# A change to a kernel

A Trainium2 kernel in raw Bass. Each change is traced through the code before it is run; then its result is given, and at the end why.

## The inputs

From the reference program:

~~~python
kernel_name = 'mk_gnn_resnorm_d4_gnn_r32_ba1c04'
~~~

The reference program's inputs, by name, type and shape:

~~~text
x: float32 [3125, 16]
src: int32 [103125]
dst: int32 [103125]
edge_attr_16: float32 [103125, 16]
edge_attr_4: float32 [103125, 4]
edge_type_8: int32 [103125]
edge_type_90: int32 [103125]
edge_weight1: float32 [103125, 1]
node_vec1: float32 [3125, 1]
L0_gnn_eps1: float32 []
L0_gnn_w1a: float32 [16, 16]
L0_gnn_b1a: float32 [16]
L0_gnn_w1b: float32 [16, 16]
L0_gnn_b1b: float32 [16]
L0_gnn_eps2: float32 []
L0_gnn_w2a: float32 [16, 16]
L0_gnn_b2a: float32 [16]
L0_gnn_w2b: float32 [16, 16]
L0_gnn_b2b: float32 [16]
L1_gnn_emb_w: float32 [16, 128]
L1_gnn_emb_b: float32 [128]
L1_gnn_edge_w1: float32 [4, 260, 128]
L1_gnn_edge_b1: float32 [4, 128]
L1_gnn_edge_w2: float32 [4, 128, 128]
L1_gnn_edge_b2: float32 [4, 128]
L1_gnn_node_w1: float32 [4, 256, 128]
L1_gnn_node_b1: float32 [4, 128]
L1_gnn_node_w2: float32 [4, 128, 128]
L1_gnn_node_b2: float32 [4, 128]
L1_gnn_out_w: float32 [128, 16]
L1_gnn_out_b: float32 [16]
L2_gnn_Ws: float32 [16, 16]
L2_gnn_Wa: float32 [1, 48]
L2_gnn_weight: float32 [30, 16, 16]
L2_gnn_w_comp: float32 [90, 30]
L3_gnn_W1: float32 [8, 16, 32]
L3_gnn_root1: float32 [16, 32]
L3_gnn_b1: float32 [32]
L3_gnn_W2: float32 [8, 32, 16]
L3_gnn_root2: float32 [32, 16]
L3_gnn_b2: float32 [16]
~~~

## The kernel

This version passes the check below. Parts that the changes do not touch are left out, as marked.

~~~python
from contextlib import ExitStack
import concourse.bass as bass
from concourse import mybir
from concourse.bass import IndirectOffsetOnAxis
F32 = mybir.dt.float32
I32 = mybir.dt.int32
BF16 = mybir.dt.bfloat16
ALU = mybir.AluOpType
ACT = mybir.ActivationFunctionType
AX = mybir.AxisListType
P = 128
N, FIN = 3125, 16
E = 103125
NB = -(-N // P)
# ... lines 15 to 30 left out
T = -(-E // (P * 8)) * 8
FULL = E // T
TAIL = E - FULL * T
W = 8
HID, L = 128, 4
NREL, NBAS, NTYPE = 90, 30, 8
J = 4
Q = T // J
KS = 32
# ... lines 40 to 49 left out
def gnn_kernel(nc, a, out):
    with ExitStack() as ctx:
        def sb(name, shape, dt=F32, st=None):
            return (st or ctx).enter_context(nc.sbuf_tensor(name, shape, dt))
        def dram(name, shape, dt=F32):
            return nc.dram_tensor(name, shape, dt, kind="Internal").ap()
        def sem(name):
            return ctx.enter_context(nc.semaphore(name))
# ... lines 58 to 71 left out
        v_chain, a_chain, p_chain = Chain("v_chain"), Chain("a_chain"), Chain("p_chain")
        sp_dma, pool_dma, act_dma = Chain("sp_dma"), Chain("pool_dma"), Chain("act_dma")
# ... lines 74 to 78 left out
        list_s = dram("list_by_src", [P * NT + T, W])
# ... lines 80 to 86 left out
        meet_at = dram("meet_at", [4, NIP], I32)
        meet_l2 = dram("meet_l2", [NIP // G, 2 * G], I32)
# ... lines 89 to 95 left out
        iota8 = sb("iota8", [P, NTYPE])
        x = sb("x", [P, NB, FIN])
        nodev = sb("nodev", [P, NB])
# ... lines 99 to 102 left out
        nrm_d = sb("nrm_d", [P, NB, NTYPE])
        nothing = sb("nothing", [P, 512], BF16)
        a_rows = sb("a_rows", [P, 2, FIN])
        a_cols = sb("a_cols", [FIN, 3])
        ps = ctx.enter_context(nc.psum_tensor("ps", [P, 8 * 512], F32))
        banks = [ps[:, 512 * i:512 * (i + 1)] for i in range(8)]
        def by_edge(dst, src, lo=0, hi=T):
            pairs, full16 = [], FULL // 16 * 16
            for p0, p1 in ((0, full16), (full16, FULL)):
                v = src[p0 * T:p1 * T]
                v = v.rearrange("(p t) -> p t", t=T) if len(src.shape) == 1 else v.rearrange("(p t) k -> p t k", t=T)
                pairs.append((dst[p0:p1], v[:, lo:hi]))
            n = min(hi, TAIL) - lo
            if n > 0:
                v = src[FULL * T + lo:FULL * T + lo + n]
# ... lines 118 to 130 stand in the diff
                    p_chain(pool, pool.memset(ident[:, :], 0.0))
                    p_chain(pool, pool.affine_select(out=ident[:, :], in_=ident[:, :], compare_op=ALU.not_equal,
                                                     fill=1.0, base=0, pattern=[[-1, P]], channel_multiplier=1))
                    kw = dict(allow_small_or_imprecise_dtypes=True)
                    p_chain(pool, pool.iota(iota_row[:, :], [[1, P]], base=0, channel_multiplier=0, **kw))
                    p_chain(pool, pool.iota(iota_p[:, :], [[0, 1]], base=0, channel_multiplier=1, **kw))
# ... lines 137 to 161 stand in the diff
                    v_chain(dve, dve.tensor_copy(a_rows[:, :, :], banks[0][:, 0:32].rearrange("p (k i) -> p k i", k=2)))
                    v_chain(dve, dve.tensor_copy(a_cols[:, :], banks[1][0:FIN, 0:3]))
                @block.tensor
                def _(pe):
                    pe.wait_ge(to_pe.sem, b_pe + 1)
                    pe.matmul(banks[0][:, 0:16], wab[:, 0, :], ws[:, :], start=True, stop=True)
                    pe.matmul(banks[0][:, 16:32], wab[:, 1, :], ws[:, :], start=True, stop=True)
                    pe.matmul(banks[1][0:FIN, 0:3], ws[:, :], wa[:, :], start=True, stop=True).then_inc(from_pe.sem, 1)
        n_b = sb("n_b", [P, NB])
        at_b = sb("at_b", [P, NB])
        nxt = sb("nxt", [P, 1])
        same = sb("same", [P, P])
        before = sb("before", [P, P])
        lower = sb("lower", [P, P])
        tri = sb("tri", [P, P])
        mine = sb("mine", [P, J, NB])
        with ExitStack() as st:
            rec = sb("rec", [P, T, W], F32, st)
            sbf = sb("sbf", [P, T], BF16, st)
# ... lines 181 to 193 stand in the diff
                padt = sb("padt", [P, NT // 8, W], F32, sa)
                iota_dump = sb("iota_dump", [P, T], F32, sa)
                s_row = sb("s_row", [P, P], F32, sa)
# ... lines 197 to 254 stand in the diff
                        v_chain(dve, dve.tensor_copy(p_int[:, 0:1], iota_p[:, :]))
                        v_chain(dve, dve.tensor_scalar(p_int[:, 1:2], p_int[:, 0:1], KS - 1, None, ALU.bitwise_and))
                        v_chain(dve, dve.tensor_scalar(p_int[:, 2:3], p_int[:, 0:1], KS.bit_length() - 1, None, ALU.arith_shift_right))
                        v_chain(dve, dve.tensor_copy(s_col[:, 0:2], p_int[:, 1:3]))
                        v_chain(dve, dve.tensor_scalar(s_col[:, 2:3], s_col[:, 1:2], 0.0, None, ALU.is_equal))
                        dve.wait_ge(s_rows, 1)
                        v_chain(dve, dve.tensor_scalar(same[:, :], s_row[:, :], s_col[:, 0:1], None, ALU.is_equal))
                        v_chain(dve, dve.tensor_scalar(before[:, :], j_row[:, :], s_col[:, 1:2], None, ALU.is_gt))
# ... lines 263 to 288 stand in the diff
            off = sb("off", [P, NB], F32, st)
            tot = sb("tot", [P, 2], F32, st)
            toti = sb("toti", [P, 1], I32, st)
            oht = sb("oht_p", [P, 2, 2 * P], F32, st)
            ohtb = sb("ohtb_p", [P, 2, 2 * P], BF16, st)
            apart = sb("apart", [P, 2, 2, J, P], BF16, st)
            eqm = sb("eqm", [P, 2, 2 * J, P], BF16, st)
            starts = sb("starts", [P, 2, 2, J, NB], F32, st)
            picked = sb("picked", [P, 2 * J, NB], F32, st)
            posf = sb("posf", [P, 2 * J], F32, st)
            posi = sb("posi", [P, 3, 2 * J], I32, st)
# ... lines 300 to 306 stand in the diff
            scattered = [sem("scattered0"), sem("scattered1")]
            upto_ex = upto[:, 0:NB * Q].rearrange("p (d q) -> p d q", d=NB)
            upto_in = upto[:, 1:1 + NB * Q].rearrange("p (d q) -> p d q", d=NB)
            ohd_f = ohd[:, :, :, :].rearrange("p q j d -> p (q j) d")
            HQ = Q // 2
            QB = 20
            CB = [(q, min(QB, Q - q)) for q in range(0, Q, QB)]
            NBT = Q // 2
            def batches(eng, step):
# ... lines 316 to 322 left out
            with nc.Block() as block:
                @block.gpsimd
                def _(pool):
                    def scatter(b, h, i, more):
                        pool.wait_ge(ring_ready, b + 1)
                        pool_gate(pool)
                        for c in range(2 * J):
                            pool.indirect_dma_start(list_s[:, :], IndirectOffsetOnAxis(ap=rpos[:, h, c:c + 1], axis=0),
                                                    ring[:, h, c, :], None).then_inc(scattered[h], 16)
                    batches(pool, scatter)
                    for h in range(2):
                        pool.wait_ge(scattered[h], (NBT + 1 - h) // 2 * 2 * J * 16)
                @block.tensor
                def _(pe):
                    for b, (q0, nq) in enumerate(CB):
                        if b >= 2:
                            pe.wait_ge(s_evd, 2 * (b - 1))
                            pe.wait_ge(s_eva, 2 * (b - 1))
# ... lines 341 to 347 stand in the diff
                                          ohd[:, q, :, :].rearrange("p j d -> p (j d)"), start=True, stop=True)
                        m.then_inc(s_cnt, 1)
                    pe.wait_ge(s_sum, 1)
                    pe.matmul(banks[5][:, 0:NB], same[:, :], cnt[:, :], start=True, stop=True)
                    pe.matmul(banks[5][:, NB:2 * NB], before[:, :], cnt[:, :], start=True, stop=True).then_inc(s_two, 1)
                    pe.wait_ge(s_sum, 2)
                    pe.matmul(banks[6][:, 0:1], lower[:, :], tot[:, 0:1], start=True, stop=True).then_inc(s_two, 1)
                    def turn(b, h):
                        if not isinstance(b, int) or b >= 2:
                            pe.wait_ge(r_cp, b - 1)
                        for i in range(2):
                            m = pe.transpose(banks[7 * h][:, 0:P].bitcast(BF16)[:, i * P:(i + 1) * P],
                                             ohs[:, bass.ds(2 * b + i, 1), :, :].rearrange("p q j s -> p (q j s)"), identb[:, :])
# ... lines 361 to 369 left out
                    def pairs(b, h):
# ... lines 371 to 373 left out
                        for i in range(2):
                            r = banks[5 + h][:, i * J * NB:(i + 1) * J * NB]
                            pe.matmul(r, oht[:, h, i * P:(i + 1) * P], starts[:, h, i, :, :].rearrange("p j d -> p (j d)"), start=True, stop=False)
                            for j in range(J):
                                m = pe.matmul(r[:, j * NB:(j + 1) * NB], eqm[:, h, i * J + j, :],
                                              ohd_f[:, bass.ds((2 * b + i) * J + j, 1), :].rearrange("p q d -> p (q d)"),
                                              start=False, stop=(j == J - 1))
# ... lines 381 to 391 left out
                def count_of(b, j):
                    q0, nq = CB[b]
                    n = -(-nq // 5)
                    src = ps[KS * j:KS * (j + 1), 2048 * (b % 2):2048 * (b % 2) + 512 * n].rearrange("p (k c) -> p k c", c=512)
                    w = min(5, nq)
                    src = src[:, :, 0:w * J * NB].rearrange("p k (q j d) -> p k q j d", q=w, j=J)[:, :, :, j, :].rearrange("p k q d -> p d k q")
                    return upto_in[KS * j:KS * (j + 1), :, q0:q0 + nq].rearrange("p d (k q) -> p d k q", k=n), src
                @block.scalar
                def _(act):
                    for b in range(len(CB)):
                        act.wait_ge(s_cnt, b + 1)
                        for j in (2, 3):
                            d, v = count_of(b, j)
                            act.activation(d, v, ACT.Copy).then_inc(s_eva, 1)
                    def step(b, h):
# ... lines 407 to 410 left out
                        act.activation(oht[:, h, :], got, ACT.Copy)
                        for j in range(J):
                            rows = slice(KS * j, KS * (j + 1))
                            act.activation(apart[rows, h, :, j, :], got[rows, :].rearrange("p (i e) -> p i e", i=2), ACT.Copy)
                        act.activation(ohtb[:, h, :], got, ACT.Copy).then_inc(r_cp, 1)
                    step(0, 0)
                    step(1, 1)
                    def later(b, h, i, more):
                        if more or b + 2 < NBT:
                            step(b + 2, h)
                    batches(act, later)
                @block.vector
                def _(dve):
                    v_chain(dve, dve.memset(upto[:, 0:1], 0.0))
                    v_chain(dve, dve.memset(apart[:, :, :, :, :], 0.0))
                    v_chain(dve, dve.tensor_copy(identb[:, :], ident[:, :]))
# ... lines 427 to 435 stand in the diff
                    for b in range(len(CB)):
                        dve.wait_ge(s_cnt, b + 1)
                        for j in (0, 1):
                            d, v = count_of(b, j)
                            dve.tensor_copy(d, v).then_inc(s_evd, 1)
                    dve.wait_ge(s_evd, 2 * len(CB))
                    dve.wait_ge(s_eva, 2 * len(CB))
                    v_chain(dve, dve.tensor_tensor_scan(upto[:, 1:1 + NB * Q], upto[:, 1:1 + NB * Q], upto[:, 1:1 + NB * Q], 0.0, ALU.add, ALU.bypass))
                    dve.tensor_tensor(cnt[:, :], upto_in[:, :, Q - 1], upto_ex[:, :, 0], ALU.subtract).then_inc(s_sum, 1)
# ... lines 445 to 447 left out
                    v_chain(dve, dve.tensor_scalar(tot[:, 0:1], tot[:, 0:1], float(P - 1), None, ALU.add))
# ... lines 449 to 458 left out
                    v_chain(dve, dve.tensor_scalar(tot[:, 1:2], banks[6][:, 0:1], float(P), None, ALU.mult))
                    v_chain(dve, dve.tensor_scalar(at_b[:, :], at_b[:, :], tot[:, 1:2], None, ALU.add))
                    v_chain(dve, dve.tensor_tensor(off[:, :], off[:, :], at_b[:, :], ALU.add))
                    v_chain(dve, dve.tensor_tensor(upto_ex[:, :, :], upto_ex[:, :, :], off[:, :, None].to_broadcast([P, NB, Q]), ALU.add))
                    def masked(b, h):
# ... lines 464 to 466 left out
                        dve.tensor_tensor(starts[:, h, :, :, :],
                                          upto_ex[:, :, bass.ds(2 * b, 2)].rearrange("p d q -> p q d")[:, :, None, :].to_broadcast([P, 2, J, NB]),
                                          mine[:, None, :, :].to_broadcast([P, 2, J, NB]), ALU.mult)
                        for i in range(2):
                            m = dve.tensor_tensor(eqm[:, h, J * i:J * (i + 1), :], banks[1 + 2 * h + i].rearrange("p (j e) -> p j e", j=J),
                                                  tri[:, None, :].to_broadcast([P, J, P]), ALU.mult)
                        m.then_inc(r_eqm, 1)
                    def place(b, h, i):
# ... lines 475 to 478 left out
                        then(dve.tensor_tensor(picked[:, :, :], banks[5 + h][:, 0:2 * J * NB].rearrange("p (c d) -> p c d", d=NB),
                                               ohd_f[:, bass.ds(2 * J * b, 2 * J), :], ALU.mult), 1)
# ... lines 481 to 485 left out
                        then(dve.scalar_tensor_tensor(posf[:, :], posi[:, 1, :], float(NT), posi[:, 2, :], ALU.mult, ALU.add), 5)
                        if not isinstance(b, int) or b >= 2:
                            dve.wait_ge(scattered[h], i * (2 * J * 16))
                        dve.tensor_copy(ring[:, h, :, :].rearrange("p (q j) w -> p q j w", j=J),
                                        rec[:, :, :].rearrange("p (j q) w -> p q j w", j=J)[:, bass.ds(2 * b, 2), :, :])
                        dve.tensor_tensor(rpos[:, h, :].rearrange("p (q j) -> p q j", j=J), posf[:, :].rearrange("p (q j) -> p q j", j=J),
                                          dump[:, :].rearrange("p (j q) -> p q j", j=J)[:, bass.ds(2 * b, 2), :], ALU.add).then_inc(ring_ready, 1)
# ... lines 493 to 498 left out
        col_p = sb("col_p", [P, NT], I32)
        loc_p = sb("loc_p", [P, NT])
        w_p = sb("w_p", [P, NT])
        at_p = sb("at_p", [1, G3, 4], I32)
        to_p = sb("to_p", [1, G3 // 2, 8], I32)
        rel_s = sb("rel_s", [P, NT], I32)
# ... lines 505 to 507 left out
        with ExitStack() as st:
# ... lines 509 to 513 left out
            li = sb("li", [P, 2, NT], I32, st)
# ... lines 515 to 524 left out
            bi = sb("bi", [32, 3, NB], I32, st)
# ... lines 526 to 532 left out
            mi = sb("mi", [P, 4, IC], I32, st)
            mf = sb("mf", [P, 5, IC], F32, st)
            meet = sb("meet", [P, 2, IC], F32, st)
            at_i = sb("at_i", [P, 4, IC], I32, st)
            l2_i = sb("l2_i", [P, IC // G, 2 * G], I32, st)
# ... lines 538 to 545 left out
            b_l, b_rows, b_cum, b_pre, b_meet, b_tm, b_const = (sem("b_" + n) for n in ("l", "rows", "cum", "pre", "meet", "tm", "const"))
# ... lines 547 to 552 left out
            with nc.Block() as block:
# ... lines 554 to 564 left out
                def _(sp):
# ... lines 566 to 568 left out
                    sp_dma(sp, sp.dma_start(bucket_rows.rearrange("r (s d) -> s r d", s=NB), bf[B0, 3:5, :]), 16)
                    sp.dma_start(cum_row[:, :], bucket_rows[0:1, :].to_broadcast([P, NB * NB])).then_inc(b_rows, 16)
                    sp.dma_start(v_row[:, :], bucket_rows[1:2, :].to_broadcast([P, NB * NB])).then_inc(b_rows, 16)
                    sp.wait_ge(b_meet, 1)
                    sp_dma(sp, sp.dma_start(meet_rows.rearrange("r (p c) -> p r c", p=P), meet[:, :, :]), 16)
                    sp.dma_start(t_row[:, :], meet_rows[0:1, 0:NIN].to_broadcast([P, NIN])).then_inc(b_tm, 16)
                    sp.dma_start(d_row[:, :], meet_rows[1:2, 0:NIN].to_broadcast([P, NIN])).then_inc(b_tm, 16)
# ... lines 576 to 623 left out
                def _(dve):
# ... lines 625 to 639 left out
                    v_chain(dve, dve.tensor_scalar(bf[B0, 0, :], bf[B0, 0, :], 2048.0, float(KS), ALU.add, ALU.mult))
# ... lines 641 to 646 left out
                    v_chain(dve, dve.tensor_scalar(blk_s[0:1, :], blkt[0:1, :], float(P), None, ALU.mult))
# ... lines 648 to 654 left out
                    for c in range(IC):
                        v_chain(dve, dve.scalar_tensor_tensor(junk[:, :], iota_k[:, :], kk[:, c:c + 1], v_row[:, :], ALU.is_equal, ALU.mult,
                                                              accum_out=vv[:, c:c + 1]))
                    v_chain(dve, dve.tensor_copy(mi[:, 0, :], vv[:, :]))
                    v_chain(dve, dve.tensor_scalar(mi[:, 1, :], mi[:, 0, :], KS - 1, None, ALU.bitwise_and))
                    v_chain(dve, dve.tensor_scalar(mi[:, 0, :], mi[:, 0, :], KS.bit_length() - 1, None, ALU.arith_shift_right))
                    v_chain(dve, dve.tensor_copy(mf[:, 0:2, :], mi[:, 0:2, :]))
                    v_chain(dve, dve.scalar_tensor_tensor(meet[:, 0, :], mf[:, 0, :], -2048.0, iv[:, :], ALU.add, ALU.add))
                    v_chain(dve, dve.tensor_scalar(mf[:, 2, :], vv[:, :], 0.0, FAR, ALU.is_equal, ALU.mult))
                    dve.scalar_tensor_tensor(meet[:, 1, :], mf[:, 1, :], float(P), mf[:, 2, :], ALU.mult, ALU.subtract).then_inc(b_meet, 1)
# ... lines 665 to 668 left out
                    v_chain(dve, dve.tensor_scalar(mf[:, 3, :], mf[:, 3, :], float(NB - 1), None, ALU.min))
# ... lines 670 to 674 left out
                    v_chain(dve, dve.tensor_scalar(at_i[:, 1, :], mf[:, 3, :], float(P), None, ALU.mult))
                    v_chain(dve, dve.scalar_tensor_tensor(at_i[:, 2, :], mf[:, 1, :], 56.0, mf[:, 4, :], ALU.mult, ALU.add))
                    v_chain(dve, dve.tensor_scalar(at_i[:, 3, :], mf[:, 1, :], float(P), None, ALU.mult))
                    v_chain(dve, dve.tensor_scalar(l2_i[:, :, G:2 * G], mf[:, 1, :].rearrange("p (g j) -> p g j", j=G), 32.0, None, ALU.mult))
                    v_chain(dve, dve.scalar_tensor_tensor(mf[:, 2, :], meet[:, 0, :], 0.0, mf[:, 2, :], ALU.max, ALU.add))
                    dve.tensor_scalar(l2_i[:, :, 0:G], mf[:, 2, :].rearrange("p (g j) -> p g j", j=G), float(NT2 - 1), None, ALU.min).then_inc(b_meet, 1)
# ... lines 681 to 687 left out
                    v_chain(dve, dve.tensor_scalar(li[:, 0, :], li[:, 1, :], NTYPE - 1, None, ALU.bitwise_and))
                    v_chain(dve, dve.tensor_copy(typ_s[:, :], li[:, 0, :]))
                    v_chain(dve, dve.tensor_scalar(rel_s[:, :], li[:, 1, :], NTYPE.bit_length() - 1, None, ALU.arith_shift_right))
# ... lines 691 to 697 left out
                    v_chain(dve, dve.scalar_tensor_tensor(blkt[:, :], blkt[:, :], float(P), loc_s[:, :], ALU.mult, ALU.add))
                    v_chain(dve, dve.scalar_tensor_tensor(rel_s[:, :], blkt[:, :], float(NREL), rel_s[:, :], ALU.mult, ALU.add))
                    dve.wait_ge(b_tm, 32)
                    for c in range(8):
                        dve.tensor_scalar(sel[0:C8, c, :], t_row[0:C8, :], tcol[0:C8, c:c + 1], None, ALU.is_equal).then_inc(b_sel, 1)
# ... lines 703 to 718 left out
            ci = sb("ci", [P, 3, 8], I32, st)
# ... lines 720 to 725 left out
            with nc.Block() as block:
# ... lines 727 to 747 left out
                def _(act):
                    rows = rowbuf[0:C8, :, :, :].rearrange("t k c p -> t c k p")
                    act.activation(ea12[0:C8, :, 0, :, :], rows, ACT.Copy).then_inc(c_ea, 1)
                    act.wait_ge(c_free, 1)
                    act.activation(ea12[0:C8, :, 1, :, :], rows, ACT.Copy).then_inc(c_ea, 1)
                    act.wait_ge(c_free, 2)
                    act.activation(ea12[0:C8, :, 2, :, :], rows, ACT.Copy).then_inc(c_ea, 1)
# ... lines 755 to 785 left out
                def _(dve):
# ... lines 787 to 793 left out
                    rows = rowbuf[0:C8, :, :, :].rearrange("t k c p -> t c k p")
                    then(dve.tensor_scalar(blkc[0:C8, 1, :], low, float((NB - 1) * P), None, ALU.min))
# ... lines 796 to 802 left out
                    then(dve.scalar_tensor_tensor(mine_a, rank, float(NA), single, ALU.is_lt, ALU.mult))
                    then(dve.tensor_scalar(rank, rank, float(NA), None, ALU.min))
# ... lines 805 to 823 left out
                    for c in range(8):
                        dve.tensor_scalar(perm[0:C8, c, :], iota_n[0:C8, :], pos_a[:, c:c + 1], None, ALU.is_equal).then_inc(c_pos, 1)
# ... lines 826 to 833 left out
                    for q in range(2):
                        dve.wait_ge(c_ea, q + 1)
                        dve.tensor_tensor(rows, rows, ea12[0:C8, :, q, :, :], ALU.subtract).then_inc(c_free, 1)
                    for i in range(2):
# ... lines 838 to 841 left out
                        dve.tensor_scalar(col_p[:, at], banks[5][:, 0:HN], float(NP - 1), None, ALU.min)
# ... lines 843 to 879 left out
        def edge_pass(mode, table, wide, width):
# ... lines 881 to 898 left out
            with ExitStack() as st:
                from_at = sb(f"from_at{turn}", [1, NIN], I32, st)
                to_at = sb(f"to_at{turn}", [1, NIN], I32, st)
# ... lines 902 to 905 left out
                oh8 = sb(f"oh8_i{turn}", [P, U, M, NTYPE], F32, st)
                rhs = sb(f"rhs_i{turn}", [P, U, M, stride], dt, st)
                with nc.Block() as block:
                    @block.sync
                    def _(sp):
                        sp.dma_start(from_at[:, :], meet_at[(1 if fourth else 0):(2 if fourth else 1), 0:NIN]).then_inc(i_at, 16)
                        sp.dma_start(to_at[:, :], meet_at[(3 if masked else 2):(4 if masked else 3), 0:NIN]).then_inc(i_at, 16)
                        def fetch(k, h):
# ... lines 914 to 916 left out
                            sp.dma_start(places[:, h, :], place_i[0:1, bass.ds(n * M * P, M * P)].to_broadcast([P, M * P])).then_inc(i_pl[h], 16)
# ... lines 918 to 973 left out
                    def _(act):
                        act.wait_ge(i_at, 32 * (turn + 1))
                        def take(k, h):
# ... lines 977 to 980 left out
                            act.activation(rhs[:, h, :, 0:48], got_at(h).rearrange("p (j f) -> p j f", j=M), ACT.Copy).then_inc(i_rhs, 1)
                        def copy(k, h):
# ... lines 983 to 988 left out
                            for j in range(own, M):
                                if fourth:
                                    m = act.activation(near[:, h, j, :].rearrange("p (q f) -> p q f", q=3), table[:, :, bass.ds(at[j], P)], ACT.Copy)
                                else:
                                    m = act.activation(near[:, h, j, :], table[:, bass.ds(at[j if masked else j - own], 48)], ACT.Copy)
# ... lines 994 to 1002 left out
                    def _(dve):
                        def build(k, h):
# ... lines 1005 to 1010 left out
                            dve.tensor_scalar(oht[:, h, :], places[:, h, :], iota_p[:, 0:1], None, ALU.is_equal)
                            if mode != "second":
                                o8 = oh8[:, h, :, :] if masked else rhs[:, h, :, 48:56]
                                dve.tensor_tensor(o8, iota8[:, None, :].to_broadcast([P, M, NTYPE]),
                                                  typ_i[:, bass.ds(n * M, M)][:, :, None].to_broadcast([P, M, NTYPE]), ALU.is_equal)
                            dve.tensor_tensor(ohi[:, h, :, :], iota_row[:, None, :].to_broadcast([P, M, P]),
                                              dst_i[:, bass.ds(n * M, M)][:, :, None].to_broadcast([P, M, P]), ALU.is_equal).then_inc(i_oh, 1)
                        def mask(k, h):
# ... lines 1019 to 1021 left out
                            f = P // NTYPE
                            o8 = oh8[:, h, :, :, None].to_broadcast([P, M, NTYPE, f])
                            got = (got_at(h).rearrange("p (j f) -> p j f", j=M)[:, :, None, :].to_broadcast([P, M, NTYPE, f]) if third else
                                   got_at(h).rearrange("p (j r f) -> p j r f", j=M, r=NTYPE))
                            dve.tensor_tensor(rhs[:, h, :, :].rearrange("p j (r f) -> p j r f", r=NTYPE), got, o8, ALU.mult).then_inc(i_rhs, 1)
# ... lines 1027 to 1035 left out
        def split(dve, parts, src, tmp_):
            hi, mid, lo = parts
            v_chain(dve, dve.tensor_copy(hi, src))
            v_chain(dve, dve.tensor_tensor(tmp_, src, hi, ALU.subtract))
            v_chain(dve, dve.tensor_copy(mid, tmp_))
            v_chain(dve, dve.tensor_tensor(tmp_, tmp_, mid, ALU.subtract))
            v_chain(dve, dve.tensor_copy(lo, tmp_))
# ... lines 1043 to 1047 left out
        def message_pass():
            with ExitStack() as st:
                idx = sb("idx_m", [P, U, G], I32, st)
# ... lines 1051 to 1054 left out
                at_m = sb("at_m", [1, NIN * 2], I32, st)
                with nc.Block() as block:
# ... lines 1057 to 1088 left out
                    def _(act):
                        def indices(k, h):
# ... lines 1091 to 1094 left out
                            act.activation(idx[:, h, :], rel_s[:, bass.ds((k * U + h) * G, G)], ACT.Copy).then_inc(d_idx, 1)
                        def step(k, h):
# ... lines 1097 to 1102 left out
                            act.activation(rhs[:, bass.ds(n * G, G), 16:32], got[:, h, :, 0:16], ACT.Copy)
                            act.wait_ge(d_part, n + 1)
                            for j in range(G):
                                m = act.activation(rhs[:, bass.ds(n * G + j, 1), 0:16].rearrange("p t f -> p (t f)"), got[:, h, j, 0:16], ACT.Copy,
                                                   scale=gate[:, h, j:j + 1])
# ... lines 1108 to 1112 left out
                    def _(dve):
                        def build(k, h):
# ... lines 1115 to 1117 left out
                            dve.tensor_tensor(ohi[:, h, :, :], iota_row[:, None, :].to_broadcast([P, G, P]),
                                              dst_i[:, bass.ds(n * G, G)][:, :, None].to_broadcast([P, G, P]), ALU.is_equal).then_inc(d_ohi, 1)
# ... lines 1120 to 1168 left out
        def row(t, f=FIN):
            return t[:, None, :].to_broadcast([P, NB, f])
        def each(t, f=FIN):
            return t[:, :, None].to_broadcast([P, NB, f])
# ... lines 1173 to 1186 left out
        def load(pairs):
            with nc.Block() as block:
                @block.sync
                def _(sp):
                    with nc.allow_non_contiguous_dma(reason="small weights"):
                        for d, s_ in pairs:
                            sp.dma_start(d, s_).then_inc(sp_dma.sem, 16)
                            sp_dma.n += 16
                    sp.wait_ge(sp_dma.sem, sp_dma.n)
        def save(pairs):
            load(pairs)
        def column(v):
            return v.rearrange("(p a) -> p a", a=1)
        def spread(v, n):
            return v.rearrange("(a n) -> a n", a=1).to_broadcast([P, n])
        with ExitStack() as st:
# ... lines 1203 to 1210 left out
            hT = sb("hT", [FIN, NP], F32, st)
            h1T = sb("h1T", [FIN, NP], F32, st)
            load([(w1a[:, :], a["L0_gnn_w1a"]), (w1b[:, :], a["L0_gnn_w1b"]), (w2a[:, :], a["L0_gnn_w2a"]),
                  (w2b[:, :], a["L0_gnn_w2b"]), (b1a[:, :], column(a["L0_gnn_b1a"])), (b2a[:, :], column(a["L0_gnn_b2a"])),
                  (b1b[:, :], spread(a["L0_gnn_b1b"], 16)), (b2b[:, :], spread(a["L0_gnn_b2b"], 16)),
                  (eps[:, 0:1], a["L0_gnn_eps1"].to_broadcast([P, 1])), (eps[:, 1:2], a["L0_gnn_eps2"].to_broadcast([P, 1]))])
            for layer, (wa_, ba_, wb_, bb_) in enumerate(((w1a, b1a, w1b, b1b), (w2a, b2a, w2b, b2b))):
                h_in = x if layer == 0 else h
                with nc.Block() as block:
# ... lines 1220 to 1225 stand in the diff
                with nc.Block() as block:
                    @block.vector
                    def _(dve):
                        for k, b, n in HB:
                            if layer == 0:
                                v_chain(dve, dve.tensor_scalar(nrm_d[:, b:b + n, :], summed(k, n)[:, :, 48:56], 1.0, None, ALU.max))
                            v_chain(dve, dve.scalar_tensor_tensor(agg[:, b:b + n, :], h_in[:, b:b + n, :], eps[:, layer:layer + 1],
                                                                  summed(k, n)[:, :, 0:16], ALU.mult, ALU.add))
                            for q in (1, 2):
                                v_chain(dve, dve.tensor_tensor(agg[:, b:b + n, :], agg[:, b:b + n, :], summed(k, n)[:, :, 16 * q:16 * q + 16], ALU.add))
# ... lines 1236 to 1274 left out
        def edge_mlp(layer, we36, w2, b1, b2):
# ... lines 1276 to 1285 left out
            with ExitStack() as st:
                qidx = sb(f"qidx{layer}", [P, U3, M3], I32, st)
# ... lines 1288 to 1299 left out
                with nc.Block() as block:
# ... lines 1301 to 1313 left out
                    def _(sp):
                        def fetch(k, h):
# ... lines 1316 to 1320 left out
                            sp.dma_start(places[:, h:h + 2, :].rearrange("p g e -> p (g e)"),
                                         place_p[bass.ds(n * M3, 2 * M3), :].rearrange("(a t) p -> a (t p)", a=1).to_broadcast([P, 2 * GW])).then_inc(m_pl[q], 16)
                            sp.dma_start(nears[:, h:h + 2, :],
                                         near_p[bass.ds(n * M3, 2 * M3), :].rearrange("(a g j) p -> a g j p", a=1, j=M3)[:, :, 2, :].to_broadcast([P, 2, P])).then_inc(m_pl[q], 16)
# ... lines 1325 to 1433 left out
                    def _(dve):
# ... lines 1435 to 1440 left out
                        def seed(k, h):
                            n = k * U3 + h
                            dve.wait_ge(m_h2, g0 + n + 1)
                            dve.tensor_copy(z2.rearrange("p (j f) -> p j f", j=M3), b2[:, None, :].to_broadcast([P, M3, HID])).then_inc(m_seed, 1)
                        def build(k, h):
# ... lines 1446 to 1451 left out
                            if h % 4 != 3:
                                dve.tensor_scalar(ohn[:, h, :], nears[:, h, :], iota_p[:, 0:1], None, ALU.is_equal)
                            dve.tensor_scalar(oht[:, h, :], places[:, h, :], iota_p[:, 0:1], None, ALU.is_equal).then_inc(m_oht, 1)
                        def build_m(k, h):
# ... lines 1456 to 1458 left out
                            for j in range(M3):
                                t = n * M3 + j
                                m = dve.tensor_scalar(ohm[:, h % 2, j, :], iota_row[:, :], loc_p[:, bass.ds(t, 1)],
                                                      w_p[:, bass.ds(t, 1)], ALU.is_equal, ALU.mult)
# ... lines 1463 to 1474 left out
                        dve.tensor_copy(z2.rearrange("p (j f) -> p j f", j=M3), b2[:, None, :].to_broadcast([P, M3, HID])).then_inc(m_seed, 1)
# ... lines 1476 to 1479 left out
        with ExitStack() as st:
# ... lines 1481 to 1505 left out
            with nc.Block() as block:
                @block.vector
                def _(dve):
                    v_chain(dve, dve.memset(maskT[:, :], 0.0))
                    for q, (lo, hi) in enumerate(((0, 12), (12, 24), (24, 36))):
                        v_chain(dve, dve.tensor_scalar(part36[:, 0:1], iota_p[0:36, :], float(lo), None, ALU.is_ge))
                        v_chain(dve, dve.tensor_scalar(part36[:, 1:2], iota_p[0:36, :], float(hi), None, ALU.is_lt))
                        v_chain(dve, dve.tensor_tensor(third[:, q:q + 1], part36[:, 0:1], part36[:, 1:2], ALU.mult))
            ew1, nw1 = a["L1_gnn_edge_w1"], a["L1_gnn_node_w1"]
            load([(maskT[:, 0:N], a["node_vec1"].rearrange("n a -> a n").to_broadcast([P, N])),
# ... lines 1516 to 1525 left out
            u_sum_v, u_sum_a, u_one, u_mid, u_two, u_new, u_pq, u_hi, u_rest, u_split = (
                Signal("u_" + n) for n in ("sum_v", "sum_a", "one", "mid", "two", "new", "pq", "hi", "rest", "split"))
            def chunk_blocks(c):
                return range(4 * c, min(4 * c + 4, NB))
            def update(layer):
# ... lines 1531 to 1542 left out
                with nc.Block() as block:
# ... lines 1544 to 1588 left out
                    def _(act):
                        if not first:
                            for i in (1, 3, 5):
                                act.activation(aggT[:, 512 * i:512 * i + 512], banks[i], ACT.Copy).then_inc(u_sum_a.sem, 1)
# ... lines 1593 to 1599 left out
                        def leave(b):
# ... lines 1601 to 1603 left out
                            act.activation(p_out[:, b % 4, 0, :], pq_bank(b)[:, 0:HID], ACT.Copy)
                            act.activation(q_out[:, b % 4, :], pq_bank(b)[:, HID:2 * HID], ACT.Copy).then_inc(u_hi.sem, 1)
# ... lines 1606 to 1635 left out
                    def _(pool):
                        def mine_of(q):
                            return third[:, q:q + 1].to_broadcast([36, L * HID])
                        if first:
                            p_chain(pool, pool.tensor_copy(we_part[:, :], we[:, :]))
                            p_chain(pool, pool.tensor_tensor(we36[:, :], we_part[:, :], mine_of(0), ALU.mult))
                            for q in (1, 2):
                                p_chain(pool, pool.tensor_tensor(we[:, :], we[:, :], we_part[:, :], ALU.subtract))
                                p_chain(pool, pool.tensor_copy(we_part[:, :], we[:, :]))
                                p_chain(pool, pool.tensor_tensor(we_mine[:, :], we_part[:, :], mine_of(q), ALU.mult))
# ... lines 1646 to 1756 left out
        with ExitStack() as st:
# ... lines 1758 to 1837 left out
            full = (N // P) * P
# ... lines 1839 to 1857 left out
~~~

## The check

Each version is built for the chip and then run in the instruction-level simulator with its race detector on. The run must end, and the outputs must be finite and agree with the reference within bounds. A version can fail by a data race, a semaphore race, a deadlock, NaN or inf, wrong values, a read of memory that it has not written, or a refusal by the build. The simulator fills memory that was never written with NaN and refuses most reads of bytes that still belong to an earlier tile. The race detector takes semaphore waits and drains, with what follows from them, as order. Queue order serves between TensorE's matmuls and transposes, except in the row-tile case below; on another engine it does not order a compute instruction's write after an earlier compute instruction's read, whatever the distance. It also counts as data races, when nothing orders them, two engines on one PSUM bank and 32-partition quadrant, reads included; two matmuls from different row tiles of one tiling mode into one bank and quadrant; and two Pool instructions in which different Q7 cores both read or both write the same 16 partitions, the cores being counted from each operand's start partition. A wait on an engine's compute instruction covers its earlier compute instructions. Most reads of SBUF or PSUM bytes last written under another tensor's name are refused, padding included.

## Change 1, to the kernel above

~~~diff
--- before.py
+++ after.py
@@ -118,13 +118,14 @@
                 v = v.rearrange("(p t) -> p t", p=1) if len(src.shape) == 1 else v.rearrange("(p t) k -> p t k", p=1)
                 pairs.append((dst[FULL:FULL + 1, 0:n], v))
             return pairs
+        s_x = sem("s_x")
         with ExitStack() as st:
             ws = sb("ws", [FIN, FIN], F32, st)
             wa = sb("wa", [FIN, 3], F32, st)
             wab = sb("wab", [FIN, 2, P], F32, st)
             ones16 = sb("ones16", [FIN, P], F32, st)
             b_pe, b_fpe = to_pe.base(1), from_pe.base(1)
-            s_init = sem("s_init")
+            s_init, s_wsa = sem("s_init"), sem("s_wsa")
             with nc.Block() as block:
                 @block.gpsimd
                 def _(pool):
@@ -137,25 +138,24 @@
                     p_chain(pool, pool.iota(iota8[:, :], [[1, NTYPE]], base=0, channel_multiplier=0, **kw))
                 @block.sync
                 def _(sp):
-                    sp.wait_ge(s_init, 1)
                     with nc.allow_non_contiguous_dma(reason="small weights"):
-                        sp_dma(sp, sp.dma_start(ws[:, :], a["L2_gnn_Ws"]), 16)
-                        sp_dma(sp, sp.dma_start(wa[:, :], a["L2_gnn_Wa"].rearrange("a (k o) -> o (a k)", k=3)), 16)
+                        sp.dma_start(ws[:, :], a["L2_gnn_Ws"]).then_inc(s_wsa, 16)
+                        sp.dma_start(wa[:, :], a["L2_gnn_Wa"].rearrange("a (k o) -> o (a k)", k=3)).then_inc(s_wsa, 16)
                         full = (N // P) * P
-                        sp_dma(sp, sp.dma_start(x[:, 0:N // P, :], a["x"][0:full, :].rearrange("(b p) f -> p b f", p=P)), 16)
-                        sp_dma(sp, sp.dma_start(x[0:N - full, NB - 1, :], a["x"][full:N, :]), 16)
+                        sp.wait_ge(s_init, 1)
+                        sp.dma_start(x[:, 0:N // P, :], a["x"][0:full, :].rearrange("(b p) f -> p b f", p=P)).then_inc(s_x, 16)
+                        sp.dma_start(x[0:N - full, NB - 1, :], a["x"][full:N, :]).then_inc(s_x, 16)
                         nv = a["node_vec1"].rearrange("n a -> (n a)")
-                        sp_dma(sp, sp.dma_start(nodev[:, 0:N // P], nv[0:full].rearrange("(b p) -> p b", p=P)), 16)
-                        sp_dma(sp, sp.dma_start(nodev[0:N - full, NB - 1:NB], nv[full:N].rearrange("(p a) -> p a", a=1)), 16)
-                n_dma = sp_dma.n
+                        sp.dma_start(nodev[:, 0:N // P], nv[0:full].rearrange("(b p) -> p b", p=P)).then_inc(s_x, 16)
+                        sp.dma_start(nodev[0:N - full, NB - 1:NB], nv[full:N].rearrange("(p a) -> p a", a=1)).then_inc(s_x, 16)
                 @block.vector
                 def _(dve):
                     v_chain(dve, dve.memset(x[:, :, :], 0.0))
+                    dve.memset(nodev[:, :], 0.0).then_inc(s_init, 1)
                     v_chain(dve, dve.memset(nothing[:, :], 0.0))
                     v_chain(dve, dve.memset(epst[:, :], EPS))
                     v_chain(dve, dve.memset(ones16[:, :], 1.0))
-                    dve.memset(nodev[:, :], 0.0).then_inc(s_init, 1)
-                    dve.wait_ge(sp_dma.sem, n_dma)
+                    dve.wait_ge(s_wsa, 32)
                     v_chain(dve, dve.tensor_scalar(wab[:, 0, :], ones16[:, :], wa[:, 1:2], None, ALU.mult))
                     dve.tensor_scalar(wab[:, 1, :], ones16[:, :], wa[:, 2:3], None, ALU.mult).then_inc(to_pe.sem, 1)
                     dve.wait_ge(from_pe.sem, b_fpe + 1)
@@ -181,13 +181,13 @@
             dbf = sb("dbf", [P, T], BF16, st)
             dump = sb("dump", [P, T], F32, st)
             iota_b = sb("iota_b", [P, KS], BF16, st)
+            ohs = sb("ohs", [P, Q, J, KS], BF16, st)
             with ExitStack() as sa:
                 srct = sb("srct", [P, T], I32, sa)
                 dstt = sb("dstt", [P, T], I32, sa)
                 t8 = sb("t8", [P, T], I32, sa)
                 t90 = sb("t90", [P, T], I32, sa)
                 ti = sb("ti", [P, T], I32, sa)
-                tk = sb("tk", [P, T], I32, sa)
                 ew = sb("ew", [P, T], F32, sa)
                 ea4 = sb("ea4", [P, T, 4], F32, sa)
                 ea16 = sb("ea16", [P, T, FIN], F32, sa)
@@ -197,58 +197,70 @@
                 j_row = sb("j_row", [P, P], F32, sa)
                 p_int = sb("p_int", [P, 3], I32, sa)
                 s_col = sb("s_col", [P, 3], F32, sa)
-                s_pad, s_load, s_ew, s_fill, s_rows = sem("s_pad"), sem("s_load"), sem("s_ew"), sem("s_fill"), sem("s_rows")
+                s_pad, s_load, s_type, s_ew, s_fill, s_rows = (sem("s_" + n) for n in ("pad", "load", "type", "ew", "fill", "rows"))
+                s_tails, s_tails4, s_tails16 = (sem("s_" + n) for n in ("tails", "tails4", "tails16"))
+                s_pack, s_times = sem("s_pack"), sem("s_times")
                 s_ea = [sem(f"s_ea{q}") for q in range(4)]
                 TQ = T // 4
                 with nc.Block() as block:
                     @block.gpsimd
                     def _(pool):
                         kw = dict(allow_small_or_imprecise_dtypes=True)
+                        pool.memset(ea16[P - 32:P, TAIL:T, :], 0.0).then_inc(s_tails16, 1)
+                        pool.wait_ge(s_tails16, 1)
                         p_chain(pool, pool.iota(s_row[:, :], [[0, J], [1, KS]], base=0, channel_multiplier=0, **kw))
                         p_chain(pool, pool.iota(j_row[:, :], [[1, J], [0, KS]], base=0, channel_multiplier=0, **kw))
                         p_chain(pool, pool.memset(tri[:, :], 1.0))
                         p_chain(pool, pool.affine_select(out=tri[:, :], in_=tri[:, :], compare_op=ALU.is_gt, fill=0.0,
                                                          base=0, pattern=[[1, P]], channel_multiplier=-1))
                         pool.iota(iota_dump[:, :], [[1, T]], base=P * NT, channel_multiplier=0, **kw).then_inc(s_rows, 1)
-                        for q in (2, 3):
+                        for k, q in ((0, 2), (1, 0)):
                             lo, hi = q * TQ, (q + 1) * TQ
-                            pool.wait_ge(s_ea[q], 16 * len(by_edge(ea16, a["edge_attr_16"], lo, hi)))
-                            p_chain(pool, pool.tensor_tensor(ea16[:, lo:hi, :], ea16[:, lo:hi, :],
-                                                             a_rows[:, 0:1, :].to_broadcast([P, TQ, FIN]), ALU.mult))
+                            pool.wait_ge(s_times, k + 1)
                             for m in (8, 4, 2):
                                 p_chain(pool, pool.tensor_tensor(ea16[:, lo:hi, 0:m], ea16[:, lo:hi, 0:m], ea16[:, lo:hi, m:2 * m], ALU.add))
                             p_chain(pool, pool.tensor_tensor(rec[:, lo:hi, 7], ea16[:, lo:hi, 0], ea16[:, lo:hi, 1], ALU.add))
                     @block.sync
                     def _(sp):
-                        sp.wait_ge(s_pad, 1)
+                        sp.wait_ge(s_tails, 4)
                         with nc.allow_non_contiguous_dma(reason="records"):
                             for t, v in ((srct, a["src"]), (dstt, a["dst"]), (t8, a["edge_type_8"]), (t90, a["edge_type_90"])):
                                 for d, v_ in by_edge(t, v):
-                                    sp.dma_start(d, v_).then_inc(s_load, 16)
+                                    sp.dma_start(d, v_).then_inc(s_load if t in (srct, dstt) else s_type, 16)
+                            sp.wait_ge(s_tails16, 1)
                             for q in (2, 0, 3, 1):
                                 for d, v_ in by_edge(ea16[:, q * TQ:(q + 1) * TQ, :], a["edge_attr_16"], q * TQ, (q + 1) * TQ):
                                     sp.dma_start(d, v_).then_inc(s_ea[q], 16)
                     @block.scalar
                     def _(act):
-                        act.wait_ge(s_pad, 1)
+                        act.wait_ge(s_tails4, 2)
                         with nc.allow_non_contiguous_dma(reason="records"):
                             for t, v in ((ew, a["edge_weight1"].rearrange("e a -> (e a)")), (ea4, a["edge_attr_4"])):
                                 for d, v_ in by_edge(t, v):
                                     act.dma_start(d, v_).then_inc(s_ew, 16)
+                            act.wait_ge(s_pad, 1)
                             view = list_s[0:P * NT, :].rearrange("(p t) w -> p t w", p=P)
                             for c in range(8):
                                 act.dma_start(view[:, c * (NT // 8):(c + 1) * (NT // 8), :], padt[:, :, :]).then_inc(s_fill, 16)
+                        act.wait_ge(s_load, 2 * 3 * 16)
+                        act.activation(rec[:, :, 1], dstt[:, :], ACT.Copy).then_inc(s_pack, 1)
+                        act.wait_ge(s_ew, 2 * 3 * 16)
+                        act.activation(rec[:, :, 2], ew[:, :], ACT.Copy).then_inc(s_pack, 1)
+                        act.activation(rec[:, :, 3:7], ea4[:, :, :], ACT.Copy).then_inc(s_pack, 1)
+                        for q in (2, 0, 3, 1):
+                            lo, hi = q * TQ, (q + 1) * TQ
+                            act.wait_ge(s_ea[q], 16 * len(by_edge(ea16, a["edge_attr_16"], lo, hi)))
+                            for f in range(FIN):
+                                m = act.activation(ea16[:, lo:hi, f], ea16[:, lo:hi, f], ACT.Copy, scale=a_rows[:, 0, f:f + 1])
+                            m.then_inc(s_times, 1)
                         act.wait_ge(s_fill, 128)
                     @block.vector
                     def _(dve):
                         lastp = slice(P - 32, P)
-                        v_chain(dve, dve.memset(srct[lastp, TAIL:T], 1 << 20))
-                        v_chain(dve, dve.memset(dstt[lastp, TAIL:T], 1 << 20))
-                        v_chain(dve, dve.memset(t8[lastp, TAIL:T], 0))
-                        v_chain(dve, dve.memset(t90[lastp, TAIL:T], 0))
-                        v_chain(dve, dve.memset(ew[lastp, TAIL:T], 0.0))
-                        v_chain(dve, dve.memset(ea4[lastp, TAIL:T, :], 0.0))
-                        v_chain(dve, dve.memset(ea16[lastp, TAIL:T, :], 0.0))
+                        for t, none in ((srct, 1 << 20), (dstt, 1 << 20), (t8, 0), (t90, 0)):
+                            dve.memset(t[lastp, TAIL:T], none).then_inc(s_tails, 1)
+                        dve.memset(ew[lastp, TAIL:T], 0.0).then_inc(s_tails4, 1)
+                        dve.memset(ea4[lastp, TAIL:T, :], 0.0).then_inc(s_tails4, 1)
                         v_chain(dve, dve.memset(padt[:, :, :], 0.0))
                         dve.memset(padt[:, :, 1:2], FAR).then_inc(s_pad, 1)
                         v_chain(dve, dve.tensor_copy(iota_b[:, :], iota_row[:, 0:KS]))
@@ -263,26 +275,25 @@
                         v_chain(dve, dve.tensor_tensor(before[:, :], before[:, :], same[:, :], ALU.mult))
                         v_chain(dve, dve.tensor_scalar(mine[:, :, :], j_row[:, :].rearrange("p (j s) -> p j s", j=J)[:, :, 0:NB], s_col[:, 1:2], None, ALU.is_equal))
                         v_chain(dve, dve.tensor_scalar(lower[:, :], s_row[:, :], s_col[:, 0:1], s_col[:, 2:3], ALU.is_gt, ALU.mult))
-                        dve.wait_ge(s_load, 4 * 3 * 16)
+                        dve.wait_ge(s_load, 2 * 3 * 16)
                         v_chain(dve, dve.tensor_scalar(ti[:, :], srct[:, :], 7, None, ALU.arith_shift_right))
                         v_chain(dve, dve.tensor_copy(sbf[:, :], ti[:, :]))
                         v_chain(dve, dve.tensor_scalar(ti[:, :], dstt[:, :], 7, None, ALU.arith_shift_right))
                         v_chain(dve, dve.tensor_copy(dbf[:, :], ti[:, :]))
+                        for j in range(J):
+                            dve.tensor_tensor(ohs[:, :, j, :], iota_b[:, None, :].to_broadcast([P, Q, KS]),
+                                              sbf[:, j * Q:(j + 1) * Q][:, :, None].to_broadcast([P, Q, KS]), ALU.is_equal)
                         v_chain(dve, dve.tensor_scalar(ti[:, :], srct[:, :], P - 1, None, ALU.bitwise_and))
-                        v_chain(dve, dve.scalar_tensor_tensor(tk[:, :], t90[:, :], float(NTYPE), t8[:, :], ALU.mult, ALU.add))
-                        v_chain(dve, dve.scalar_tensor_tensor(rec[:, :, 0], tk[:, :], float(P), ti[:, :], ALU.mult, ALU.add))
-                        v_chain(dve, dve.tensor_copy(rec[:, :, 1], dstt[:, :]))
+                        dve.wait_ge(s_type, 2 * 3 * 16)
+                        v_chain(dve, dve.scalar_tensor_tensor(t8[:, :], t90[:, :], float(NTYPE), t8[:, :], ALU.mult, ALU.add))
+                        v_chain(dve, dve.scalar_tensor_tensor(rec[:, :, 0], t8[:, :], float(P), ti[:, :], ALU.mult, ALU.add))
+                        dve.wait_ge(s_rows, 1)
                         v_chain(dve, dve.scalar_tensor_tensor(dump[:, :], srct[:, :], float(1 << 20), iota_dump[:, :], ALU.is_ge, ALU.mult))
-                        dve.wait_ge(s_ew, 2 * 3 * 16)
-                        v_chain(dve, dve.tensor_copy(rec[:, :, 2], ew[:, :]))
-                        v_chain(dve, dve.tensor_copy(rec[:, :, 3:7], ea4[:, :, :]))
-                        for q in (0, 1):
+                        for k, q in ((2, 3), (3, 1)):
                             lo, hi = q * TQ, (q + 1) * TQ
-                            dve.wait_ge(s_ea[q], 16 * len(by_edge(ea16, a["edge_attr_16"], lo, hi)))
-                            v_chain(dve, dve.tensor_tensor(ea16[:, lo:hi, :], ea16[:, lo:hi, :],
-                                                           a_rows[:, 0:1, :].to_broadcast([P, TQ, FIN]), ALU.mult))
+                            dve.wait_ge(s_times, k + 1)
                             v_chain(dve, dve.tensor_reduce(rec[:, lo:hi, 7], ea16[:, lo:hi, :], AX.X, ALU.add))
-            ohs = sb("ohs", [P, Q, J, KS], BF16, st)
+                        dve.wait_ge(s_pack, 3)
             ohd = sb("ohd", [P, Q, J, NB], BF16, st)
             upto = sb("upto", [P, 1 + NB * Q], F32, st)
             cnt = sb("cnt", [P, NB], F32, st)
@@ -300,7 +311,7 @@
             identb = sb("identb", [P, P], BF16, st)
             ring = sb("ring", [P, 2, 2 * J, W], F32, st)
             rpos = sb("rpos", [P, 2, 2 * J], I32, st)
-            s_ohs, s_ohd, s_cnt, s_evd, s_eva = (sem("s_" + n) for n in ("ohs", "ohd", "cnt", "evd", "eva"))
+            s_ohd, s_cnt, s_evd, s_eva = (sem("s_" + n) for n in ("ohd", "cnt", "evd", "eva"))
             s_sum, s_two = sem("s_sum"), sem("s_two")
             r_tr, r_cp, r_eq, r_eqm, r_pair, r_sel, r_place, ring_ready = (
                 sem("r_" + n) for n in ("tr", "cp", "eq", "eqm", "pair", "sel", "place", "ready"))
@@ -341,7 +352,6 @@
                         for i in range(nq):
                             q = q0 + i
                             if q % HQ == 0:
-                                pe.wait_ge(s_ohs, J * (q // HQ + 1))
                                 pe.wait_ge(s_ohd, J * (q // HQ + 1))
                             m = pe.matmul(banks[4 * (b % 2) + i // 5][:, i % 5 * J * NB:(i % 5 + 1) * J * NB],
                                           ohs[:, q, :, :].rearrange("p j s -> p (j s)"),
@@ -427,9 +437,6 @@
                     for hf in range(2):
                         for j in range(J):
                             lo = hf * HQ
-                            dve.tensor_tensor(ohs[:, lo:lo + HQ, j, :], iota_b[:, None, :].to_broadcast([P, HQ, KS]),
-                                              sbf[:, j * Q + lo:j * Q + lo + HQ][:, :, None].to_broadcast([P, HQ, KS]),
-                                              ALU.is_equal).then_inc(s_ohs, 1)
                             dve.tensor_tensor(ohd[:, lo:lo + HQ, j, :], iota_b[:, None, 0:NB].to_broadcast([P, HQ, NB]),
                                               dbf[:, j * Q + lo:j * Q + lo + HQ][:, :, None].to_broadcast([P, HQ, NB]),
                                               ALU.is_equal).then_inc(s_ohd, 1)
@@ -1220,6 +1227,7 @@
                     @block.vector
                     def _(dve):
                         if layer == 0:
+                            dve.wait_ge(s_x, 64)
                             v_chain(dve, dve.tensor_scalar(eps[:, :], eps[:, :], 1.0, None, ALU.add))
                         split(dve, [x3[:, :, q, :] for q in range(3)], h_in[:, :, :], tmp[:, :, :])
                 edge_pass("first" if layer == 0 else "second", x3[:, :, :, :].rearrange("p b q f -> p (b q f)"), 48, 56 if layer == 0 else 48)
~~~

### Trace

1. Hunks in order.
- H1: new `s_x`, `s_wsa`.
- H2: `ws`/`wa` loads lose the `s_init` wait and count on `s_wsa`; `x`/`nodev` loads count on `s_x`, unchained; `nodev` memset moves up.
- H3: `ohs` is allocated before scope `sa`; `tk` is dropped.
- H4: `s_load` is split into `s_load` and `s_type`; new `s_tails`, `s_tails4`, `s_tails16`, `s_pack`, `s_times`; the `ea16` tail memset goes to Pool; ScalarE packs `rec[..,1:7]` and scales `ea16`; Pool reduces quarters 2, 0.
- H5: DVE builds `ohs` here, writes `t8` in place, reduces quarters 3, 1.
- H6–H8: `s_ohs`, its PE wait and the old `ohs` build go.
- H9: `dve.wait_ge(s_x, 64)` before `split`.

2. Constants. NB = 25. T = ceil(103125/1024)·8 = 808. FULL = 127, TAIL = 103125 − 102616 = 509. Q = 202, TQ = 202. `by_edge` gives pairs for partitions 0–112 and 112–127, plus a tail pair when `min(hi, TAIL) - lo > 0`. Whole tensors get 3 DMAs. Quarters: q0 n = 202, q1 202, q2 105, q3 negative, so 3, 3, 3, 2 DMAs.

3. First block, weights. No memset touches `ws` or `wa`, so dropping `s_init` there loses nothing. Two DMAs give `s_wsa` 32 and the wait is for 32, the full count. PE reads `ws`, `wa` behind `to_pe`, raised after that wait. `s_init` rides on the `nodev` memset, which follows the `x` memset on DVE, so `sp.wait_ge(s_init, 1)` covers both before the loads.

4. `x` and `nodev` loads. Four DMAs into disjoint regions give 64 (columns 0:24 in full, column 24 on 53 partitions). The old `dve.wait_ge(sp_dma.sem, n_dma)` covered them; now only H9 waits. The printed reads of `x` are `split` and the `agg` step, both after `dve.wait_ge(s_x, 64)`. No reader of `nodev` is printed; those lines are left out. Both tensors live in `ctx`, so their bytes are not reused while the loads fly.

5. Tail memsets against loads. DVE raises `s_tails` four times and `sp.wait_ge(s_tails, 4)` takes all four. The memset covers partitions 96–127, columns 509–807, which the loads overwrite on 96–126, so this wait is needed and present. `s_tails4` reaches 2 and ScalarE waits for 2. Pool's `ea16` memset raises `s_tails16`; SP waits for 1 before the `ea16` DMAs, and Pool waits for it too before its `iota`, keeping the two Pool instructions apart. `memset` into SBUF from partition 96 is legal for Pool. `padt` is read by the fill DMAs only after `act.wait_ge(s_pad, 1)`.

6. Load counts. `s_load`: 2 tensors × 3 × 16 = 96, both waiters use `2 * 3 * 16`. `s_type` and `s_ew` are also 96 and waited in full. `t in (srct, dstt)` is true by identity for those two; for `t8` and `t90` it falls to the handles' equality, which the Trainium skill does not say anything about. `s_ea[q]` waits are 48, 48, 32, 48 for q = 2, 0, 3, 1, matching step 2.

7. ScalarE scaling. The 16 activations per quarter work in place on distinct `f` columns, so none writes what another reads. The `scale` pointer `a_rows[:, 0, f:f + 1]` is fp32 SBUF, written in the first block. `s_times` comes from one engine in order q = 2, 0, 3, 1, values 1 to 4. Pool waits 1 for q2, 2 for q0; DVE waits 3 for q3, 4 for q1. Each matches, and the increment on the last activation covers the earlier fifteen. Partition 127's padding in q2 and q3 is the Pool zero, ordered through `s_tails16`, the DMA and `s_ea`. The `rec` fields are disjoint per engine: 0 and half of 7 on DVE, 1–6 on ScalarE, the other half of 7 on Pool. `dve.wait_ge(s_pack, 3)` collects ScalarE's three. The int32 source `dstt` holds values up to 2^20, exact in fp32.

8. New `ohs` builds and their DVE neighbours. The four `tensor_tensor` read `iota_b` and `sbf`, both written earlier in chained instructions, and carry no increment. The next line, `v_chain(... ti[:, :], srct ... bitwise_and)`, writes `ti`. Does it overtake a read of `ti`? The last reader is `tensor_copy(dbf, ti)`, and the old code had these two adjacent with only `v_chain` between. The `Chain` body is left out. The call shape `v_chain(dve, dve.op(...))` builds the instruction first, so any wait it emits falls after that instruction, ahead of the four builds; that wait still precedes the `ti` write. The builds write `ohs` only, and the following chained instruction covers them.

9. In-place `t8`. `scalar_tensor_tensor(t8, t90, 8.0, t8)` reads and writes the same elements with the same pattern; values stay below 720. The `t8` tail memset is unchained but lies before many chained instructions, and the load is covered by `s_type`. `rec[:, :, 0]` then reads the chained result.

10. PE without `s_ohs`. `ohs` is finished in the earlier block, on DVE. PE still waits on `s_ohd`, raised by later DVE instructions, which covers the earlier DVE writes. `ohs` is written in full under its own name: j = 0..3, all 202 q, 32 columns.

11. Space in scope `sa`, bytes per partition. New: `ohs` 202·4·32·2 = 51712, minus `tk` 3232. Known terms: `rec` 25856, `sbf`+`dbf` 3232, `dump` 3232, `iota_b` 64, `ohs` 51712, five int tiles 16160, `ew` 3232, `ea4` 12928, `ea16` 51712, `iota_dump` 3232, `s_row`+`j_row` 1024, small 24: total 172408. Printed `ctx` tensors add `x` 1600, `nrm_d` 800, `nothing` 1024, four [P, P] 2048, `mine` 400 and small ones, about 6500. That is about 179000 against about 212992 usable, per the Trainium skill, "SBUF — State Buffer". `padt` is 4·NT bytes, and NT and some `ctx` tensors are left out, so the total cannot be closed; roughly 33 KiB remain for them, with NT of the order of T costing about 3 KiB.

12. Reuse after `sa`. `ohd`, `upto` and the rest land on freed `sa` bytes. DVE's own waits cover ScalarE's compute (`s_times` 4, `s_pack` 3), ScalarE waits on `s_fill` 128, and all loads are waited in full. Pool's last adds rest on the block boundary, as the Pool reductions did before the change; the printed next block takes no separate wait for them.

13. Weighing. No printed line shows a certain fault. The open points are DMAs on `s_x` left in flight across blocks, unseen readers of `nodev`, and the unclosed space sum. The riskiest new access is the in-place ScalarE scaling of `ea16` read by Pool and DVE, closed by `wait_ge(s_times, k + 1)`, with `x` closed by `dve.wait_ge(s_x, 64)`. The forecast is a pass.

Verdict before the run: it passes the check (chance of passing: 66 in 100).

### Result

The version passed the check. It also gave the right result on a Trainium2 chip.

## Why change 1 passed

A near version failed with a data race:

~~~text
RaceCondition: Serialization hazard (Pool instruction with Q7 core 0 writing SBUF partitions 96-111 then Pool instruction with Q7 core 6 writing SBUF partitions 96-111): the earlier instruction is Pool instruction #11 and engine Pool is only synchronized with Pool instructions through #10 when the current instruction issues; two Q7 cores both reading, or both writing, the same 16 SBUF partitions at the same time can corrupt data and hang the Pool engine (seen on trn2 hardware). Make the Pool engine wait for the earlier instruction's completion before it issues the current one.
Earlier instruction:
[cut]
~~~

From that version to this one:

~~~diff
--- before.py
+++ after.py
@@ -208,4 +208,5 @@
                         kw = dict(allow_small_or_imprecise_dtypes=True)
                         pool.memset(ea16[P - 32:P, TAIL:T, :], 0.0).then_inc(s_tails16, 1)
+                        pool.wait_ge(s_tails16, 1)
                         p_chain(pool, pool.iota(s_row[:, :], [[0, J], [1, KS]], base=0, channel_multiplier=0, **kw))
                         p_chain(pool, pool.iota(j_row[:, :], [[1, J], [0, KS]], base=0, channel_multiplier=0, **kw))
~~~

The change moves the `ea16` tail clear to Pool: `pool.memset(ea16[P - 32:P, TAIL:T, :], 0.0)`, starting at partition 96. The next Pool instruction is `pool.iota(s_row[:, :], ...)`, which writes all 128 partitions from 0. The check's rule: two Pool instructions in which different Q7 cores both write the same 16 partitions race unless a wait or an explicit drain orders them, cores counted from each operand's start partition. So the memset writes partitions 96-111 through core 0 and the iota through core 6 (96/16), though the tensors differ. That matches the message's cores; the instruction text is cut, but the one line that differs waits on this memset's semaphore just before this iota, so the pair is this memset and this iota. `pool.wait_ge(s_tails16, 1)` holds the iota until the memset completes, and it is the one line the near version lacks.

The Trainium skill, "GPSIMD Engine Reference", states that consecutive Pool instructions do not synchronise the cores. The message says such overlap can corrupt data and hang Pool on trn2; no chip result is given for the near version.

The trace in hindsight. The forecast was right. Step 5 decided it: it saw Pool wait on `s_tails16` "keeping the two Pool instructions apart", without naming the core 0 and core 6 overlap. Step 13 ranked the ScalarE scaling of `ea16` riskiest, not this pair. Steps 4, 8 and 11 rested on left-out lines: readers of `nodev`, the `Chain` body, NT; step 12 rested on the block boundary; step 6 left handle equality open. The pass settles these for the check: the space fits, the `s_load` and `s_type` counts are met, and no race was reported on the `s_x` loads or the reused `sa` bytes.

To carry over. When work is moved to Pool and its operand starts at a partition other than 0, check that a semaphore wait or an explicit drain separates it from a neighbouring Pool instruction that writes the same partitions from another start, even in a different tensor.
